# A change to a kernel

A Trainium2 kernel in raw Bass. Each change is traced through the code before it is run; then its result is given, and at the end why.

## The inputs

From the reference program:

~~~python
kernel_name = 'mk_flamingo_gated_d4_seqx_r8_20a6da'
~~~

The reference program's inputs, by name, type and shape:

~~~text
x: float32 [4, 256, 256]
ctx_1024: float32 [4, 256, 128]
fside_BxS2xS2_0: float32 [4, 256, 256]
g_xattn: float32 [4]
g_ffn: float32 [4]
L0_xattn_Wq: float32 [128, 128]
L0_xattn_bq: float32 [128]
L0_xattn_Wk: float32 [128, 128]
L0_xattn_bk: float32 [128]
L0_ffn_gate_W_packed: int32 [2048, 128]
L0_ffn_gate_scales: float32 [2048, 8]
L0_ffn_up_W_packed: int32 [2048, 128]
L0_ffn_up_scales: float32 [2048, 8]
L0_ffn_down_W_packed: int32 [256, 1024]
L0_ffn_down_scales: float32 [256, 64]
L1_ffn_Wr: float32 [16, 256]
L1_ffn_bias: float32 [16]
L1_ffn_Wg: float32 [16, 256, 128]
L1_ffn_Wu: float32 [16, 256, 128]
L1_ffn_Wd: float32 [16, 128, 256]
L1_ffn_sWg: float32 [256, 128]
L1_ffn_sWu: float32 [256, 128]
L1_ffn_sWd: float32 [128, 256]
L2_xattn_Wq: float32 [256, 256]
L2_xattn_bq: float32 [256]
L2_xattn_Wk: float32 [128, 256]
L2_xattn_bk: float32 [256]
L2_xattn_Wv: float32 [128, 256]
L2_xattn_bv: float32 [256]
L2_xattn_Wkv_dca: float32 [128, 512]
L2_xattn_bkv_dca: float32 [512]
L2_xattn_qn_w: float32 [16]
L2_xattn_qn_b: float32 [16]
L2_xattn_kn_w: float32 [16]
L2_xattn_kn_b: float32 [16]
L2_xattn_kn_dca_w: float32 [16]
L2_xattn_kn_dca_b: float32 [16]
L2_xattn_Wo: float32 [256, 256]
L2_xattn_bo: float32 [256]
L2_ffn_ln_w: float32 [256]
L2_ffn_ln_b: float32 [256]
L2_ffn_W1: float32 [1024, 256]
L2_ffn_b1: float32 [1024]
L2_ffn_W2: float32 [256, 1024]
L2_ffn_b2: float32 [256]
L3_xattn_in_proj_w: float32 [256, 128]
L3_xattn_conv_w: float32 [256, 1, 4]
L3_xattn_conv_b: float32 [256]
L3_xattn_x_proj_w: float32 [40, 256]
L3_xattn_dt_proj_w: float32 [256, 8]
L3_xattn_dt_proj_b: float32 [256]
L3_xattn_A_log: float32 [256, 16]
L3_xattn_D: float32 [256]
L3_ffn_gate_w: float32 [8, 256]
L3_ffn_gate_proj: float32 [8, 176, 256]
L3_ffn_up_proj: float32 [8, 176, 256]
L3_ffn_down_proj: float32 [8, 256, 176]
~~~

## The kernel

This version passes the check below. Parts that the changes do not touch are left out, as marked.

~~~python
from contextlib import ExitStack
import concourse.bass as bass
from concourse import mybir
P = 128
B, S, D, C = 4, 256, 256, 128
T = B * S
NT = T // P
KD = D // P
HALF = T // 2
TPH = HALF // P
LN_EPS = 1e-5
ROUND = 12582912.0
ALU = mybir.AluOpType
ACT = mybir.ActivationFunctionType
AX = mybir.AxisListType
# ... lines 16 to 25 left out
        self.eng, self.sem, self.n = eng, sem, 0
    def mark(self, ins):
        ins.then_inc(self.sem, 1)
        self.n += 1
    def settle(self):
        self.eng.wait_ge(self.sem, self.n)
    def link(self, ins):
        self.mark(ins)
        self.settle()
def build(nc, a, out):
    with ExitStack() as ctx:
        def sb(name, shape, dt=F32):
            return ctx.enter_context(nc.sbuf_tensor(name, shape, dt))
        s_out = ctx.enter_context(nc.semaphore("out_stored"))
        held = []
        def sem(name):
            held.append(nc.alloc_semaphore(name=name))
            return held[-1]
# ... lines 44 to 49 left out
        ps = ctx.enter_context(nc.psum_tensor("ps", [P, 8, 512], F32))
# ... lines 51 to 53 left out
        hT = sb("hT", [P, KD, T])
        ctxT = sb("ctxT", [P, T])
# ... lines 56 to 70 left out
        regA = sb("regA", [P, 12288])
        g8 = sb("g8", [P, 8])
        rt3, rt7 = sb("rt3", [P, KD, 16]), sb("rt7", [P, KD, 8])
# ... lines 74 to 79 stand in the diff
        high = ExitStack()
        regC = high.enter_context(nc.sbuf_tensor("regC", [P, WORDS_C], F32, side="right"))
        class Arena:
            def __init__(self, *regs):
                self.regs = [[r, 0, r.shape[1]] for r in regs]
            def take(self, shape, dt=F32):
                n = 1
                for s in shape:
                    n *= s
                words = n if dt in (F32, I32, U32) else (n + 1) // 2
                words = (words + 7) // 8 * 8
                for r in self.regs:
                    if r[1] + words <= r[2]:
                        v = r[0][:, r[1]:r[1] + (n if dt in (F32, I32, U32) else n // 2)]
                        r[1] += words
                        break
                else:
                    raise ValueError(f"arena full for {shape}: {[(q[1], q[2]) for q in self.regs]}")
                if dt != F32:
                    v = v.bitcast(dt)
                if len(shape) > 1:
                    names = "abcde"[:len(shape)]
                    v = v.rearrange(f"p ({' '.join(names)}) -> p {' '.join(names)}",
                                    **{k: s for k, s in zip(names[1:], shape[1:])})
                return v
# ... lines 105 to 109 left out
        def norm_on_vector(dve, v, s_var, s_sd, s_h, interleave=False, src=x, dst=h):
# ... lines 111 to 129 left out
        def turn_on_tensor(pe, src, bank0, s_src, src_at, s_turned, dst_psum=None, idn=None, after=None):
# ... lines 131 to 141 left out
        def turned(bank, pt=None):
# ... lines 143 to 273 left out
        NST, DTR, TAPS = 16, 8, 4
# ... lines 275 to 277 left out
        cw = arS.take([KD, TAPS + 3])
# ... lines 279 to 288 left out
        def stage1():
# ... lines 290 to 328 left out
            with nc.Block("stage1") as block:
# ... lines 330 to 392 left out
                    def row(g, j):
                        hf, n = divmod(g, NST)
                        if g == 0:
                            pe.wait_ge(s_max, KD)
                        else:
                            pe.wait_ge((s_bu, s_hc)[j], g)
                        r = j * NST + n
                        nc.tensor.matmul(ps[:, 6 + j, :], selb[0:3 * NBC, r:r + 1].broadcast_to([3 * NBC, P]),
                                         bcs[0:3 * NBC, hf * HALF:(hf + 1) * HALF],
                                         start=True, stop=True).then_inc((s_b, s_c)[j], 1)
# ... lines 403 to 472 left out
                def _(dve):
# ... lines 474 to 530 left out
                    def scan_group(g):
# ... lines 532 to 546 left out
                        for k in range(KD):
                            ins = nc.vector.tensor_tensor(hc[:, g % 2, k, :], hs[:, k, :], ps[:, 7, :], ALU.mult)
# ... lines 549 to 836 left out
        s_w3, s_w7 = (ctx.enter_context(nc.semaphore(n)) for n in ("w3_loaded", "w7_loaded"))
        NE3, NE7, F7 = 16, 8, 176
        KD_SLOTS = 2 * T
        NC3 = NE3 + 1
        UW3, NB3 = 4 * P + D, (KD_SLOTS + NE3 * (P - 1)) // P
        W3 = regB[:, 0:NC3 * UW3]
# ... lines 843 to 914 left out
        def turn_w5(pe, wq5, s_wq, s_wqT):
# ... lines 916 to 921 left out
            for k in range(FF // P):
                for o in range(KD):
                    c0 = (k % 4) * D + o * P
# ... lines 925 to 927 left out
        def keep_w5(act, s_wqT):
            act.wait_ge(s_wqT, 1)
# ... lines 930 to 935 stand in the diff
            fsize = [min(P, F - i * P) for i in range(FT)]
            GU = 2 * F
            DOWN = KD * GU
            NG, NY = 4, 4
            NR = 2 * NT
            lg, ex = ar.take([NT, E]), ar.take([NT, E])
            top, idx, idf, wk = ar.take([NT, 8]), ar.take([NT, 8], U32), ar.take([NT, 2]), ar.take([NT, 2])
            col = ar.take([3, NT])
            oh = ar.take([2, NT, E])
            both = ar.take([NT, E], BF16)
# ... lines 946 to 959 left out
            xg = ar.take([NG, D])
# ... lines 961 to 964 left out
            yk = ar.take([2, NT, D])
# ... lines 966 to 971 stand in the diff
                 "var sd h hTp hT v lg ein exp hrow unit both rank tokr ohr inv eb rid "
                 "xTp xT gu sil itm iTp iT y yo x").split())
            s_got = [sem(f"{tag}_got{i}") for i in range(NG)]
            s_st = [sem(f"{tag}_stored{i}") for i in range(NY)]
# ... lines 976 to 990 stand in the diff
                    if store:
# ... lines 992 to 994 left out
                                         x[:, hf * TPH:(hf + 1) * TPH, :]).then_inc(s_out, 16)
# ... lines 996 to 1001 stand in the diff
                        if b >= NG:
                            pool.wait_ge(s_xTp, b - NG + 1)
                        nc.gpsimd.indirect_dma_start(xg[:, b % NG, :], None, h_rows,
                                                     bass.IndirectOffsetOnAxis(rowid[:, b:b + 1], 0)).then_inc(s_got[b % NG], 16)
# ... lines 1006 to 1015 left out
                def _(act):
# ... lines 1017 to 1036 left out
                    for i in range(NB + 1):
                        if i < NB:
                            keep_x(i)
                        if i >= 1:
# ... lines 1041 to 1047 stand in the diff
                    turn_on_tensor(pe, h, 2, s_h, lambda t: t + 1, s_hTp)
                    pe.wait_ge(s_hT, NT // 2)
# ... lines 1050 to 1057 left out
                    flat = both.rearrange("p t e -> p (t e)")
# ... lines 1059 to 1111 left out
                    for i in range(NB + NS + 3):
# ... lines 1113 to 1118 left out
                            gate_up(i - 1, at[i - 1])
                        if 2 <= i <= NB + NS + 1:
# ... lines 1121 to 1126 stand in the diff
                def _(dve):
                    v = Steps(dve, s_v)
                    norm_on_vector(dve, v, s_var, s_sd, s_h)
# ... lines 1130 to 1135 stand in the diff
                        v.link(nc.vector.tensor_tensor(lg, psl, bias[:, :].unsqueeze(1).broadcast_to([P, NT, E]), ALU.add))
                        v.link(nc.vector.tensor_reduce(col[:, 0, :], lg, AX.X, ALU.max))
                        nc.vector.tensor_tensor(lg, lg, over(col[:, 0, :]), ALU.subtract).then_inc(s_ein, 1)
# ... lines 1139 to 1191 left out
                    for k in range(2):
                        o = slice(k * NT, (k + 1) * NT)
                        ins = nc.vector.tensor_tensor(tokr[:, o, 1, :], ohb[:, o, :],
# ... lines 1195 to 1230 left out
                    for i in range(1, NB + NS + 3):
# ... lines 1232 to 1235 left out
                        if i >= 3:
                            if i - 3 < NB:
                                keep_rows(i - 3)
                            else:
# ... lines 1240 to 1246 stand in the diff
                        v.link(nc.vector.scalar_tensor_tensor(x[:, t, :], yk[:, 0, t, :], wk[:, t, 0:1], x[:, t, :],
                                                              ALU.mult, ALU.add))
# ... lines 1249 to 1326 stand in the diff
                            sp.wait_ge(s_lhc, g - 1)
                        for j in range(2):
                            sp.dma_start(rows_l[:, g % 2, j, :], bc_rows[j * NST + n, HALF:T].partition_broadcast(P)
# ... lines 1330 to 1377 stand in the diff
                        pool.wait_ge(s_lhc, g + 1)
                        if g >= 1:
                            pool.wait_ge(s_ly, 16 * g)
                        nc.gpsimd.dma_start(yssm[:, :, HALF:T], hcl[:, g % 2], accum_op=ALU.add).then_inc(s_ly, 16)
                    pool.wait_ge(s_ly, 16 * NLATE)
# ... lines 1383 to 1416 stand in the diff
                            act.wait_ge(s_pv, NH // 2 * (b - 1))
                        dst = (k4T, q4T, q4T)[i]
                        blks = slice(hf * NBLK // 2, (hf + 1) * NBLK // 2)
                        nc.scalar.copy(flat(dst[:, b % 2, blks]), flat(ps[:, 2 * hf:2 * hf + 2, :])).then_inc(s_Te, 1)
# ... lines 1421 to 1425 left out
                    def evacuate_values(j):
                        act.wait_ge(s_pv, j + 1)
                        if j >= 2:
                            act.wait_ge(s_pt, j - 1)
                        nc.scalar.copy(pvT[0:VW, j % 2, :], ps[0:VW, 6 + j % 2, :]).then_inc(s_pe, 1)
                    def late_decays(g):
# ... lines 1432 to 1438 stand in the diff
                            src = dt_late[:, k, :].rearrange("p (b l) -> p b l", b=2)[:, :, 1:S]
                            nc.scalar.activation(dAl[:, g % 2, k, :, 1:S], src, ACT.Exp,
                                                 scale=alog_late[:, k, n:n + 1]).then_inc(s_ldA, 1)
# ... lines 1442 to 1459 left out
                    for i in range(4):
                        act.wait_ge(s_oP, i + 1)
# ... lines 1462 to 1493 stand in the diff
                            for t in range(2):
                                c0 = (blk % 2) * S + t * P
                                m = nc.tensor.transpose(ps[:, blk // 2, c0:c0 + P],
                                                        flat(src[:, b % 2, t])[:, blk * P:(blk + 1) * P], ident[:, :])
                        m.then_inc(s_T, 1)
                    def maximum_scores(b, g):
# ... lines 1500 to 1502 left out
                        for i in range(4):
                            hd = h0 + i
# ... lines 1505 to 1509 left out
                    def prepare(b, slot):
# ... lines 1511 to 1519 left out
                        elif MAX0 <= slot < MAX0 + 8:
                            if slot == MAX0:
                                pe.wait_ge(s_Te, 6 * b + 4)
                            maximum_scores(b, slot - MAX0)
                        elif slot == TM:
                            pe.wait_ge(s_qm, b + 1)
# ... lines 1526 to 1531 stand in the diff
                            pe.wait_ge(s_p, n - 1)
                        r = slice(HC * (hd % 2), HC * (hd % 2) + KA)
# ... lines 1534 to 1537 left out
                        m.then_inc(s_s2, 1)
                    def values(n):
# ... lines 1540 to 1547 stand in the diff
                            m = nc.tensor.matmul(ps[0:VW, 6 + j % 2, (n % 2) * S:(n % 2 + 1) * S], vaug[:, 2 * b + kt, hd, :],
                                                 prob[:, n % 4, kt * S:(kt + 1) * S], start=kt == 0, stop=kt == 1)
                        if n % 2:
                            m.then_inc(s_pv, 1)
                    def turn_values(j):
                        pe.wait_ge(s_pe, j + 1)
                        for i in range(4):
# ... lines 1555 to 1562 stand in the diff
                            if b >= 0:
                                if n + 1 < NHB and slot + 1 < NH:
                                    scores(n + 1)
                                values(n)
                                if n >= 2 and n % 2 == 0:
# ... lines 1568 to 1577 stand in the diff
                        for k in range(KD):
                            m = nc.tensor.matmul(ps[:, 4 + t // 2, (t % 2) * D:(t % 2 + 1) * D], hT[:, k, t * P:(t + 1) * P],
                                                 wo[:, k, :], start=k == 0, stop=k == KD - 1)
                        if t % 2:
                            m.then_inc(s_fin, 1)
                @block.vector
# ... lines 1584 to 1624 stand in the diff
                        for src, pad, lo, his, s_done in (
                                (kview, kpad, HD, (0, 2 * HD), s_kp), (groups(q), qpad, 2 * HD, (0, HD), s_qp))[which:which + 1]:
                            dst = pad[:, b % 2].rearrange("p t g d -> p (t g) d").bitcast(F32R)
                            sv = src[:, 2 * b * NH:2 * (b + 1) * NH, :]
                            for c0 in his:
                                v.mark(nc.vector.tensor_copy(dst[:, :, c0:c0 + HD], sv))
                            v.settle()
                            nc.vector.tensor_tensor(dst[:, :, lo:lo + HD], sv, dst[:, :, 0:HD].bitcast(F32),
                                                    ALU.subtract).then_inc(s_done, 1)
                    def maxima(b, g):
# ... lines 1635 to 1637 left out
                        dst = nm[:, b % 2, t, h0:h0 + 4, :].rearrange("p (c j) d -> p j c d", j=2)
# ... lines 1639 to 1658 left out
                    def late_step(g, step):
                        wide = lambda j: rows_l[:, g % 2, j, :].unsqueeze(1).broadcast_to([P, KD, HALF])
# ... lines 1661 to 1675 left out
                        else:
# ... lines 1677 to 1687 stand in the diff
                            n = b * NH + slot
# ... lines 1689 to 1694 left out
                            if n in late_at:
# ... lines 1696 to 1702 stand in the diff
                            if b + 2 < B and step == 1:
                                affine_heads(b + 2)
                            if b + 2 < B and step == 2 and b >= 0:
                                dve.wait_ge(s_T, 3 * (b + 1))
                            if b + 2 < B and step in ((2, 3) if b >= 0 else (1,)):
# ... lines 1708 to 1713 stand in the diff
                        v.link(nc.vector.tensor_tensor(q[:, 2 * i:2 * i + 2, :], ps[:, 4 + i, :].rearrange("p (t n) -> p t n", t=2),
                                                       bo.unsqueeze(1).broadcast_to([P, 2, D]), ALU.add))
# ... lines 1716 to 1863 left out
        with (nc.sbuf_tensor("k4T", [P, 2, NBLK, S], F32R) as k4T,
              nc.sbuf_tensor("q4T", [P, 2, NBLK, S], F32R) as q4T,
              nc.sbuf_tensor("regD", [P, WORDS_B - 4 * NBLK * S], F32) as regD):
            stage4(k4T, q4T, regD)
        regB = low.enter_context(nc.sbuf_tensor("regB2", [P, WORDS_B], F32))
# ... lines 1869 to 1943 left out
~~~

## The check

Each version is built for the chip and then run in the instruction-level simulator with its race detector on. The run must end, and the outputs must be finite and agree with the reference within bounds. A version can fail by a data race, a semaphore race, a deadlock, NaN or inf, wrong values, a read of memory that it has not written, or a refusal by the build. The simulator fills memory that was never written with NaN and refuses most reads of bytes that still belong to an earlier tile. The race detector takes semaphore waits and drains, with what follows from them, as order. Queue order serves between TensorE's matmuls and transposes, except in the row-tile case below; on another engine it does not order a compute instruction's write after an earlier compute instruction's read, whatever the distance. It also counts as data races, when nothing orders them, two engines on one PSUM bank and 32-partition quadrant, reads included; two matmuls from different row tiles of one tiling mode into one bank and quadrant; and two Pool instructions in which different Q7 cores both read or both write the same 16 partitions, the cores being counted from each operand's start partition. A wait on an engine's compute instruction covers its earlier compute instructions. Most reads of SBUF or PSUM bytes last written under another tensor's name are refused, padding included.

## Change 1, to the kernel above

~~~diff
--- before.py
+++ after.py
@@ -74,6 +74,8 @@
         h_rows = nc.dram_tensor("h_rows", (T, D), F32).ap()
         y_rows = nc.dram_tensor("y_rows", (31 * P, D), F32).ap()
         bias3 = sb("bias3", [P, 16])
+        qn, kn, mask = sb("qn", [P, 2, 16]), sb("kn", [P, 2, 2, 16]), sb("mask4", [P, 2, 2])
+        bvc = sb("bvc", [P, 2, KD])
         WORDS_B = WORDS_C = 13056
         low = ExitStack()
         regB = low.enter_context(nc.sbuf_tensor("regB", [P, WORDS_B], F32))
@@ -930,6 +932,67 @@
             nc.scalar.copy(W1q[:, :, :], psb[:, 2:4, 0:FF])
             act.wait_ge(s_wqT, 2)
             nc.scalar.copy(W2q[:, :, :].rearrange("p (b k) n -> p b (k n)", b=2), psb[:, 4:6, 0:FF])
+        s_w4 = ctx.enter_context(nc.semaphore("w4_loaded"))
+        NH, HD, NDCA = 16, 16, 16
+        HPAD, EPS4 = 2 * HD, 1e-6
+        NMAIN = S - NDCA
+        NG4 = 2 * NH
+        kv = regC[:, 0:NT * D].rearrange("p (t n) -> p t n", t=NT)
+        HELD4 = 4688
+        REST_C = slice(NT * D, WORDS_C - HELD4)
+        held4 = Arena(regC[:, WORDS_C - HELD4:])
+        wkv4, bkv4 = held4.take([2, 2 * D]), held4.take([2, 2 * D])
+        wq4 = held4.take([3, D])
+        bq4 = wq4[:, 2, :]
+        wk4 = held4.take([2, D])
+        ctxm, ctxd = held4.take([B, P]), held4.take([B, P])
+        mean4 = held4.take([3, 3 * NH])
+        st4, dev4 = held4.take([2, NG4]), held4.take([B, NG4])
+        LOADS4 = 12 + 16
+        heads = lambda w: w.rearrange("p t (g d) -> p (t g) d", d=HD)
+        keys_of = lambda w: w.rearrange("p t (g d) -> p (t g) d", d=HPAD)[:, :, 0:HD]
+        def load_w4(sp):
+            row = lambda nm, n: a[nm].partition_broadcast(n)
+            for dst, src in ((wkv4[:, 0, :], a["q4_wkv"]), (wkv4[:, 1, :], a["q4_wdca"]), (wq4[:, 0:2, :], a["q4_wq"]),
+                             (bkv4[:, 0, :], row("q4_bkv", P)), (bkv4[0:NMAIN - P, 1, :], row("q4_bkv", NMAIN - P)),
+                             (bkv4[NMAIN - P:P, 1, :], row("q4_bdca", NDCA)), (bq4, row("q4_bq", P)),
+                             (mask[:, :, :], a["q4_mask"]), (qn[:, :, :], row("q4_qn", P)), (kn[:, 0], row("q4_kn", P)),
+                             (kn[0:NMAIN - P, 1], row("q4_kn", NMAIN - P)), (kn[NMAIN - P:P, 1], row("q4_kd", NDCA))):
+                sp.dma_start(dst, src).then_inc(s_w4, 16)
+        def load_bv4(sp):
+            for j, nm in enumerate(("q4_bkv", "q4_bdca")):
+                cols = a[nm].rearrange("(k g two d) -> two g d k", k=KD, two=2, d=HD)[1]
+                for g in range(P // HD):
+                    sp.dma_start(bvc[g * HD:(g + 1) * HD, j, :], cols[g], allow_slow_non_contiguous=True).then_inc(s_w4, 16)
+        def split_context(pool, s_ctx):
+            c = ctxT[:, :].rearrange("p (b two n) -> p b two n", two=2, n=P)[:, :, 1, :]
+            nc.gpsimd.tensor_copy(ctxm[:, :, 0:NMAIN - P], c[:, :, 0:NMAIN - P]).then_inc(s_ctx, 1)
+            nc.gpsimd.memset(ctxm[:, :, NMAIN - P:P], 0.0).then_inc(s_ctx, 1)
+            nc.gpsimd.memset(ctxd[:, :, 0:NMAIN - P], 0.0).then_inc(s_ctx, 1)
+            nc.gpsimd.tensor_copy(ctxd[:, :, NMAIN - P:P], c[:, :, NMAIN - P:P]).then_inc(s_ctx, 1)
+        def center_weights(dve, v, s_cw):
+            dve.wait_ge(s_w4, 16 * LOADS4)
+            parts = ((keys_of(wkv4), heads(wk4)), (keys_of(bkv4), keys_of(bkv4)), (heads(wq4), heads(wq4)))
+            for i, (w, _) in enumerate(parts):
+                v.mark(nc.vector.tensor_reduce(mean4[:, i, 0:w.shape[1]], w, AX.X, ALU.add))
+            v.settle()
+            for i, (w, _) in enumerate(parts):
+                m = mean4[:, i, 0:w.shape[1]]
+                v.mark(nc.vector.tensor_scalar(m, m, 1.0 / HD, None, ALU.mult))
+            v.settle()
+            for i, (w, dst) in enumerate(parts):
+                n = w.shape[1]
+                nc.vector.tensor_tensor(dst, w, mean4[:, i, 0:n].unsqueeze(2).broadcast_to([P, n, HD]),
+                                        ALU.subtract).then_inc(s_cw, 1)
+        def project_keys(pe, b, s_k4):
+            for j in range(2):
+                o = ps[:, 6 + b % 2, j * D:(j + 1) * D]
+                if j == 0:
+                    m = nc.tensor.matmul(o, ctxT[:, 2 * b * P:(2 * b + 1) * P], wk4[:, 0, :], start=True, stop=True)
+                else:
+                    nc.tensor.matmul(o, ctxm[:, b, :], wk4[:, 0, :], start=True, stop=False)
+                    m = nc.tensor.matmul(o, ctxd[:, b, :], wk4[:, 1, :], start=False, stop=True)
+            m.then_inc(s_k4, 1)
         def sparse_moe(tag, E, F, NB, W, WE, router, gate_col, s_weights, loads, ar, shared=False, bias=None,
                        with_w5=False, store=False):
             FT = -(-F // P)
@@ -966,6 +1029,9 @@
             if with_w5:
                 raw5, wq5, tmp5, am5 = ar.take([2, KD * FF]), ar.take([2, KD * FF], BF16), ar.take([QW]), ar.take([3, QW // BLK])
                 s_wq, s_wqT = sem(f"{tag}_wq"), sem(f"{tag}_wqT")
+                s_ctx, s_cw, s_k4, s_k4e, s_k4b, s_k4q, s_k4v, s_k4s = (
+                    sem(f"{tag}_keys_" + n) for n in "ctx cw mm kept bias sq var root".split())
+                sq4 = xg.rearrange("p n d -> p (n d)").rearrange("p (n d) -> p n d", n=2)
             NS = NT if shared else 0
             (s_var, s_sd, s_h, s_hTp, s_hT, s_v, s_lg, s_ein, s_exp, s_hrow, s_unit, s_both, s_rank, s_tokr, s_ohr, s_inv, s_eb, s_rid,
              s_xTp, s_xT, s_gu, s_sil, s_itm, s_iTp, s_iT, s_y, s_yo, s_x) = (sem(f"{tag}_" + n) for n in (
@@ -976,15 +1042,19 @@
             s_yk = [sem(f"{tag}_yk{i}") for i in range(NT)]
             over = lambda v: v.unsqueeze(2).broadcast_to([P, NT, E])
             xrows = out.rearrange("b (h p) d -> p (b h) d", p=P)
+            KEYS_AT = [NB + 1 + 2 * b for b in range(B)]
             with nc.Block(tag) as block:
                 @block.sync
                 def _(sp):
                     if with_w5:
+                        load_w4(sp)
                         load_w5(sp, raw5)
                     for i in range(2):
                         sp.wait_ge(s_h, NT // 2 * (i + 1))
                         sp.dma_start(h_rows.rearrange("(t p) d -> p t d", p=P)[:, i * NT // 2:(i + 1) * NT // 2, :],
                                      h[:, i * NT // 2:(i + 1) * NT // 2, :]).then_inc(s_hrow, 16)
+                    if with_w5:
+                        load_bv4(sp)
                     for b in range(NB):
                         sp.wait_ge(s_yo, b + 1)
                         sp.dma_start(y_rows[b * P:(b + 1) * P, :], yo[:, b % NY, :]).then_inc(s_st[b % NY], 16)
@@ -996,6 +1066,8 @@
                         sp.wait_ge(s_out, 32)
                 @block.gpsimd
                 def _(pool):
+                    if with_w5:
+                        split_context(pool, s_ctx)
                     pool.wait_ge(s_hrow, 32)
                     pool.wait_ge(s_rid, 1)
                     for b in range(NB):
@@ -1041,7 +1113,21 @@
                             silu(i - 1)
                     for u in range(NB, NB + NS):
                         silu(u)
+                        if with_w5 and u in KEYS_AT:
+                            b = KEYS_AT.index(u)
+                            act.wait_ge(s_k4, b + 1)
+                            nc.scalar.copy(kv[:, 2 * b:2 * b + 2, :].rearrange("p t n -> p (t n)"),
+                                           ps[:, 6 + b % 2, :]).then_inc(s_k4e, 1)
                     if with_w5:
+                        for b in range(B):
+                            act.wait_ge(s_k4b, b + 1)
+                            if b >= 2:
+                                act.wait_ge(s_k4v, b - 1)
+                            nc.scalar.activation(sq4[:, b % 2, :], kv[:, 2 * b:2 * b + 2, :].rearrange("p t n -> p (t n)"),
+                                                 ACT.Square).then_inc(s_k4q, 1)
+                        for b in range(B):
+                            act.wait_ge(s_k4v, b + 1)
+                            nc.scalar.activation(dev4[:, b, :], dev4[:, b, :], ACT.Sqrt).then_inc(s_k4s, 1)
                         keep_w5(act, s_wqT)
                 @block.tensor
                 def _(pe):
@@ -1121,6 +1207,15 @@
                             turn_hidden(i - 2)
                         if i >= 3:
                             down(i - 3, at[i - 3])
+                        if with_w5 and i - 3 in KEYS_AT:
+                            b = KEYS_AT.index(i - 3)
+                            if b == 0:
+                                pe.wait_ge(s_ctx, 4)
+                                pe.wait_ge(s_cw, 3)
+                                pe.wait_ge(s_yo, NB)
+                            elif b >= 2:
+                                pe.wait_ge(s_k4e, b - 1)
+                            project_keys(pe, b, s_k4)
                     if with_w5:
                         turn_w5(pe, wq5, s_wq, s_wqT)
                 @block.vector
@@ -1130,6 +1225,8 @@
                     nc.vector.tensor_scalar(tri[:, :], iota[:, :], pcol[:, 0:1], None, ALU.is_gt).then_inc(s_unit, 1)
                     nc.vector.memset(ones[:, :], 1.0).then_inc(s_unit, 1)
                     nc.vector.memset(unit, 1.0).then_inc(s_unit, 1)
+                    if with_w5:
+                        center_weights(dve, v, s_cw)
                     dve.wait_ge(s_lg, 1)
                     psl = ps[:, 6, 0:NT * E].rearrange("p (t e) -> p t e", e=E)
                     if shared:
@@ -1240,7 +1337,33 @@
                                 add_shared(i - 3)
                         if with_w5:
                             quantize_w5(dve, v, i, raw5, wq5, tmp5, am5, s_wq)
+                    def key_biases(b):
+                        dve.wait_ge(s_k4e, b + 1)
+                        k_ = heads(kv[:, 2 * b:2 * b + 2, :])
+                        nc.vector.tensor_tensor(k_, k_, keys_of(bkv4), ALU.add).then_inc(s_k4b, 1)
+                    def key_variances(b):
+                        dve.wait_ge(s_k4q, b + 1)
+                        v.link(nc.vector.tensor_reduce(st4[:, b % 2, :], sq4[:, b % 2, :].rearrange("p (g d) -> p g d", d=HD),
+                                                       AX.X, ALU.add))
+                        nc.vector.tensor_scalar(dev4[:, b, :], st4[:, b % 2, :], 1.0 / HD, EPS4, ALU.mult,
+                                                ALU.add).then_inc(s_k4v, 1)
+                    def scale_keys(b):
+                        dve.wait_ge(s_k4s, b + 1)
+                        dve.wait_ge(s_k4q, b + 1)
+                        v.link(nc.vector.reciprocal(dev4[:, b, :], dev4[:, b, :]))
+                        k_ = heads(kv[:, 2 * b:2 * b + 2, :])
+                        v.link(nc.vector.tensor_tensor(k_, k_, dev4[:, b, :].unsqueeze(2).broadcast_to([P, NG4, HD]), ALU.mult))
+                    def affine_keys(b):
+                        k_ = kv[:, 2 * b:2 * b + 2, :].rearrange("p t (g d) -> p t g d", d=HD)
+                        for row, op in ((0, ALU.mult), (1, ALU.add)):
+                            v.link(nc.vector.tensor_tensor(k_, k_, kn[:, :, row, :].unsqueeze(2).broadcast_to([P, 2, NH, HD]), op))
                     for t in range(NT):
+                        if with_w5:
+                            for step in (key_biases, key_variances, scale_keys)[t // 2:t // 2 + 1]:
+                                step(2 * (t % 2))
+                                step(2 * (t % 2) + 1)
+                            if t == NT - 2:
+                                affine_keys(0)
                         dve.wait_ge(s_yk[t], 32)
                         if shared:
                             dve.wait_ge(s_x, t + 1)
@@ -1249,78 +1372,56 @@
                         nc.vector.scalar_tensor_tensor(x[:, t, :], yk[:, 1, t, :], wk[:, t, 1:2], x[:, t, :],
                                                        ALU.mult, ALU.add).then_inc(s_x, 1)
         def stage3():
-            sparse_moe("stage3", NE3, P, NB3, W3, UW3, rt3, 5, s_w3, 7, Arena(regA, regC), shared=True, bias=bias3,
+            sparse_moe("stage3", NE3, P, NB3, W3, UW3, rt3, 5, s_w3, 7, Arena(regA, regC[:, REST_C]), shared=True, bias=bias3,
                        with_w5=True)
-        NH, HD, NDCA = 16, 16, 16
-        HPAD = 2 * HD
-        SCALE4, EPS4 = HD ** -0.5, 1e-6
-        NMAIN = S - NDCA
+        SCALE4 = HD ** -0.5
         VW = 2 * (HD + 1)
         HC, KS, KA = 64, 3 * HD, 3 * HD + 4
         HPB = P // HC
         NBLK = NH // HPB
         def stage4(k4T, q4T, regD):
-            ar = Arena(regA, regD, regC)
+            ar = Arena(regA, regD, regC[:, NT * D:WORDS_C - 7 * T])
             qpad, kpad = ar.take([2, 2, NH, HC]), ar.take([2, 2, NH, HC])
-            kv = ar.take([NT, 2 * D])
             q = ar.take([NT, D])
             NG = 2 * NH
-            late = ar.take([7 * T])
+            late = regC[:, WORDS_C - 7 * T:]
             dAl = late[:, 0:2 * T].rearrange("p (r k b l) -> p r k b l", r=2, k=KD, b=2)
             rows_l = late[:, 2 * T:4 * T].rearrange("p (r j n) -> p r j n", r=2, j=2)
             dBl = late[:, 4 * T:5 * T].rearrange("p (k n) -> p k n", k=KD)
             hcl = late[:, 5 * T:7 * T].rearrange("p (r k n) -> p r k n", r=2, k=KD)
-            early = Arena(late)
+            early = Arena(late[:, 0:7 * T - HELD4])
             sq = early.take([2, NG * HD])
             vaug = ar.take([NT, NH, VW])
             prob = ar.take([4, 2 * S])
-            wq, wkv, wdca, wo = early.take([KD, D]), early.take([2 * D]), early.take([2 * D]), ar.take([KD, D])
-            ctxm, ctxd = early.take([B, P]), early.take([B, P])
-            bkv = early.take([2, 2 * D])
-            bq, bo = early.take([D]), ar.take([D])
-            qn, kn = ar.take([2, HD]), ar.take([2, 2, HD])
-            mask = ar.take([2, 2])
-            st = early.take([3, 2, NG])
-            dev = ar.take([B, 2, NG])
+            wo, bo = ar.take([KD, D]), ar.take([D])
+            st = early.take([2, NG])
+            dev = ar.take([B, NG])
             rz = ar.take([8])
             pvT = ar.take([2, 2 * S])
             nm = ar.take([2, 2, NH, 2])
             o = h
             part = cnt1[:, :].rearrange("p (c d) -> p c d", d=HD)
-            (s_var, s_sd, s_h, s_hTp, s_hT, s_wk, s_w, s_v, s_q, s_qe, s_kv, s_kve, s_kb, s_qv, s_qs, s_sqi, s_sq, s_kp, s_qp, s_T, s_Te,
-             s_s1, s_mx, s_qm, s_s2, s_p, s_pv, s_pe, s_pt, s_o, s_oP, s_oT, s_fin, s_ctx, s_va) = (
-                sem("s4_" + n) for n in ("var sd h hTp hT wk w v q qe kv kve kb qv qs sqi sq kp qp T Te s1 mx qm s2 p pv pe pt o oP oT "
-                                         "fin ctx va").split())
+            (s_var, s_sd, s_h, s_hTp, s_hT, s_bo, s_w, s_v, s_q, s_qe, s_vmm, s_vp, s_qv, s_qs, s_sq, s_kp, s_qp, s_T, s_Te,
+             s_s1, s_mx, s_qm, s_s2, s_p, s_pv, s_pe, s_pt, s_o, s_oP, s_oT, s_fin, s_va) = (
+                sem("s4_" + n) for n in ("var sd h hTp hT bo w v q qe vmm vp qv qs sq kp qp T Te s1 mx qm s2 p pv pe pt o oP oT "
+                                         "fin va").split())
             s_lrow = [sem(f"s4_late_rows{i}") for i in range(2)]
             s_ldA, s_lbu, s_lscan, s_lhc, s_ly, s_lzero = (sem("s4_late_" + n) for n in "dA bu scan hc y zero".split())
             groups = lambda w: w.rearrange("p t (g d) -> p (t g) d", d=HD)
-            kview = kv.rearrange("p t (g d) -> p (t g) d", d=HPAD)[:, :, 0:HD]
+            kview = groups(kv)
             wide = lambda c: c.unsqueeze(2).broadcast_to([P, NG, HD])
             NHB = B * NH
-            NSET, NVB = 2 + 8 + 4, 4
+            NSET, NVB = 1 + 2 + 8 + 4, 3
             TK, TQ, MAX0, TM = 0, 2, 4, 13
             def flat(v):
                 return v.rearrange("p a b -> p (a b)")
             with nc.Block("stage4") as block:
                 @block.sync
                 def _(sp):
-                    sp.dma_start(wkv, a["q4_wkv"]).then_inc(s_wk, 16)
-                    sp.dma_start(wdca, a["q4_wdca"]).then_inc(s_wk, 16)
-                    sp.dma_start(mask, a["q4_mask"]).then_inc(s_w, 16)
-                    sp.dma_start(wq, a["q4_wq"]).then_inc(s_w, 16)
-                    row = lambda nm: a[nm].partition_broadcast(P)
-                    sp.dma_start(bkv[:, 0, :], row("q4_bkv")).then_inc(s_w, 16)
-                    sp.dma_start(bkv[0:NMAIN - P, 1, :], a["q4_bkv"].partition_broadcast(NMAIN - P)).then_inc(s_w, 16)
-                    sp.dma_start(bkv[NMAIN - P:P, 1, :], a["q4_bdca"].partition_broadcast(NDCA)).then_inc(s_w, 16)
-                    sp.dma_start(bq, row("q4_bq")).then_inc(s_w, 16)
-                    sp.dma_start(bo, row("q4_bo")).then_inc(s_w, 16)
-                    sp.dma_start(qn, row("q4_qn")).then_inc(s_w, 16)
-                    sp.dma_start(kn[:, 0], row("q4_kn")).then_inc(s_w, 16)
-                    sp.dma_start(kn[0:NMAIN - P, 1], a["q4_kn"].partition_broadcast(NMAIN - P)).then_inc(s_w, 16)
-                    sp.dma_start(kn[NMAIN - P:P, 1], a["q4_kd"].partition_broadcast(NDCA)).then_inc(s_w, 16)
+                    sp.dma_start(bo, a["q4_bo"].partition_broadcast(P)).then_inc(s_w, 16)
                     sp.dma_start(wo, a["q4_wo"]).then_inc(s_w, 16)
                     sp.wait_ge(s_qs, B)
-                    sp.wait_ge(s_kb, 3 * B)
+                    sp.wait_ge(s_vp, NVB * B)
                     for g in range(NLATE):
                         n = NST - NLATE + g
                         if g >= 2:
@@ -1330,48 +1431,20 @@
                                          ).then_inc(s_lrow[g % 2], 16)
                 @block.gpsimd
                 def _(pool):
-                    c = ctxT[:, :].rearrange("p (b two n) -> p b two n", two=2, n=P)[:, :, 1, :]
-                    nc.gpsimd.tensor_copy(ctxm[:, :, 0:NMAIN - P], c[:, :, 0:NMAIN - P]).then_inc(s_ctx, 1)
-                    nc.gpsimd.memset(ctxm[:, :, NMAIN - P:P], 0.0).then_inc(s_ctx, 1)
-                    nc.gpsimd.memset(ctxd[:, :, 0:NMAIN - P], 0.0).then_inc(s_ctx, 1)
-                    nc.gpsimd.tensor_copy(ctxd[:, :, NMAIN - P:P], c[:, :, NMAIN - P:P]).then_inc(s_ctx, 1)
+                    nc.gpsimd.memset(vaug[:, 0::2, :, HD + 1:2 * HD + 1], 0.0).then_inc(s_va, 1)
                     for v_ in (qpad, kpad):
                         nc.gpsimd.memset(v_.rearrange("p a t g d -> p (a t g) d")[:, :, KS:HC], 0.0).then_inc(s_va, 1)
-                    pool.wait_ge(s_va, 2)
-                    pool.wait_ge(s_w, 16 * 12)
+                    pool.wait_ge(s_va, 3)
                     for t in range(2):
                         for j in range(4):
                             ones = kpad[:, :, t, :, KS + j]
                             nc.gpsimd.tensor_scalar(ones, ones, mask[:, t, j % 2:j % 2 + 1], None, ALU.add).then_inc(s_va, 1)
-                    pool.wait_ge(s_va, 10)
+                    pool.wait_ge(s_va, 11)
                     for par in range(2):
                         for j in range(2):
                             c0 = j * (HD + 1) + HD
                             ones = kpad[:, 0, par, :, KS + j].unsqueeze(1).broadcast_to([P, NT // 2, NH])
                             nc.gpsimd.tensor_copy(vaug[:, par::2, :, c0], ones).then_inc(s_va, 1)
-                    def add_biases(b):
-                        for t in (2 * b, 2 * b + 1):
-                            pool.wait_ge(s_kve, t + 1)
-                            nc.gpsimd.tensor_tensor(kv[:, t, :], kv[:, t, :], bkv[:, t % 2, :], ALU.add).then_inc(s_kb, 1)
-                        pool.wait_ge(s_qe, b + 1)
-                        nc.gpsimd.tensor_tensor(q[:, 2 * b:2 * b + 2, :], q[:, 2 * b:2 * b + 2, :],
-                                                bq.unsqueeze(1).broadcast_to([P, 2, D]), ALU.add).then_inc(s_kb, 1)
-                    def place_values(b):
-                        pool.wait_ge(s_kb, 3 * (b + 1))
-                        for t in (2 * b, 2 * b + 1):
-                            for j in range(2):
-                                mk = mask[:, t % 2, j:j + 1]
-                                src = kv[:, t, :].rearrange("p (g d) -> p g d", d=HPAD)[:, :, HD:HPAD]
-                                c0 = j * (HD + 1)
-                                nc.gpsimd.tensor_scalar(vaug[:, t, :, c0:c0 + HD], src, mk, None,
-                                                        ALU.mult).then_inc(s_va, 1)
-                    add_biases(0)
-                    add_biases(1)
-                    place_values(0)
-                    add_biases(2)
-                    add_biases(3)
-                    for b in range(1, B):
-                        place_values(b)
                     pool.wait_ge(s_qs, B)
                     nc.gpsimd.memset(dAl[:, :, :, :, 0:1].rearrange("p r k b l -> p (r k b) l"), 0.0).then_inc(s_lzero, 1)
                     for g in range(NLATE):
@@ -1383,34 +1456,31 @@
                 @block.scalar
                 def _(act):
                     norm_on_scalar(act, s_var, s_sd)
-                    def keep_kv(t):
-                        act.wait_ge(s_kv, t + 1)
-                        nc.scalar.copy(kv[:, t, :], ps[:, t % 4, :]).then_inc(s_kve, 1)
-                    def keep_q(b):
-                        act.wait_ge(s_q, b + 1)
-                        nc.scalar.copy(flat(q[:, 2 * b:2 * b + 2, :]), ps[:, 4 + b, :]).then_inc(s_qe, 1)
+                    def keep_values(b):
+                        act.wait_ge(s_vmm, b + 1)
+                        for t in (2 * b, 2 * b + 1):
+                            src = ps[:, b, (t % 2) * D:(t % 2 + 1) * D].rearrange("p (g d) -> p g d", d=HD)
+                            for j in range(1 + t % 2):
+                                c0 = j * (HD + 1)
+                                nc.scalar.activation(vaug[:, t, :, c0:c0 + HD], src, ACT.Copy,
+                                                     scale=mask[:, t % 2, j:j + 1]).then_inc(s_vp, 1)
                     def squares(b):
-                        act.wait_ge(s_sqi, 2 * b + 2)
-                        for i, src in enumerate((kview, groups(q))):
-                            nc.scalar.activation(sq[:, i, :].rearrange("p (g d) -> p g d", d=HD),
-                                                 src[:, NG * b:NG * (b + 1), :], ACT.Square).then_inc(s_sq, 1)
+                        act.wait_ge(s_qe, b + 1)
+                        if b >= 2:
+                            act.wait_ge(s_qv, b - 1)
+                        nc.scalar.activation(sq[:, b % 2, :], flat(q[:, 2 * b:2 * b + 2, :]), ACT.Square).then_inc(s_sq, 1)
                     def roots(b):
                         act.wait_ge(s_qv, b + 1)
-                        nc.scalar.activation(dev[:, b], st[:, 0], ACT.Sqrt).then_inc(s_qs, 1)
-                    keep_kv(0)
-                    keep_kv(1)
+                        nc.scalar.activation(dev[:, b], st[:, b % 2], ACT.Sqrt).then_inc(s_qs, 1)
+                    keep_values(0)
+                    keep_values(1)
                     for i in range(NT // 2):
                         act.wait_ge(s_hTp, i + 1)
                         nc.scalar.copy(hT[:, :, i * 2 * P:(i + 1) * 2 * P], turned(4 + i)).then_inc(s_hT, 1)
-                        if i == 0:
-                            keep_q(0)
-                    for b in range(1, B):
-                        keep_kv(2 * b)
-                        keep_kv(2 * b + 1)
-                        keep_q(b)
-                        if b == 1:
-                            squares(0)
-                            roots(0)
+                    squares(0)
+                    keep_values(2)
+                    keep_values(3)
+                    roots(0)
                     def evacuate(b, i, hf):
                         act.wait_ge(s_T, 3 * b + i + 1)
                         if i == 0 and b >= 2:
@@ -1432,7 +1502,6 @@
                         n = NST - NLATE + g
                         if g == 0:
                             act.wait_ge(s_qs, B)
-                            act.wait_ge(s_kb, 3 * B)
                         if g >= 2:
                             act.wait_ge(s_lscan, g - 1)
                         for k in range(KD):
@@ -1462,32 +1531,38 @@
                         nc.scalar.copy(hT[:, :, i * 2 * P:(i + 1) * 2 * P], turned(i)).then_inc(s_oT, 1)
                 @block.tensor
                 def _(pe):
-                    def project_kv(t):
-                        if t >= 4:
-                            pe.wait_ge(s_kve, t - 3)
-                        if t % 2 == 0:
-                            m = nc.tensor.matmul(ps[:, t % 4, :], ctxT[:, t * P:(t + 1) * P], wkv, start=True, stop=True)
-                        else:
-                            nc.tensor.matmul(ps[:, t % 4, :], ctxm[:, t // 2, :], wkv, start=True, stop=False)
-                            m = nc.tensor.matmul(ps[:, t % 4, :], ctxd[:, t // 2, :], wdca, start=False, stop=True)
-                        m.then_inc(s_kv, 1)
+                    def project_v(b):
+                        vcols = lambda i: wkv4[:, i, :].rearrange("p (g d) -> p g d", d=HPAD)[:, :, HD:HPAD]
+                        for t in (2 * b, 2 * b + 1):
+                            o_ = ps[:, b, (t % 2) * D:(t % 2 + 1) * D]
+                            if t % 2 == 0:
+                                m = nc.tensor.matmul(o_, ctxT[:, t * P:(t + 1) * P], vcols(0), start=True, stop=True)
+                            else:
+                                nc.tensor.matmul(o_, ctxm[:, b, :], vcols(0), start=True, stop=False)
+                                m = nc.tensor.matmul(o_, ctxd[:, b, :], vcols(1), start=False, stop=True)
+                        m.then_inc(s_vmm, 1)
                     def project_q(b):
                         pe.wait_ge(s_hT, b + 1)
                         for t in (2 * b, 2 * b + 1):
                             for k in range(KD):
                                 m = nc.tensor.matmul(ps[:, 4 + b, (t % 2) * D:(t % 2 + 1) * D],
-                                                     hT[:, k, t * P:(t + 1) * P], wq[:, k, :], start=k == 0, stop=k == KD - 1)
+                                                     hT[:, k, t * P:(t + 1) * P], wq4[:, k, :], start=k == 0, stop=k == KD - 1)
                         m.then_inc(s_q, 1)
-                    pe.wait_ge(s_wk, 32)
-                    project_kv(0)
-                    pe.wait_ge(s_ctx, 4)
-                    project_kv(1)
+                    def project_value_bias():
+                        pe.wait_ge(s_w, 32)
+                        pe.wait_ge(s_Te, 6 * B)
+                        for j in range(2):
+                            for k in range(KD):
+                                m = nc.tensor.matmul(ps[:, 0, 0:D], bvc[:, j, k:k + 1].broadcast_to([P, P]), wo[:, k, :],
+                                                     start=j == 0 and k == 0, stop=j == 1 and k == KD - 1)
+                        m.then_inc(s_bo, 1)
+                    project_v(0)
+                    project_v(1)
                     turn_on_tensor(pe, h, 4, s_h, lambda t: t + 1, s_hTp)
-                    pe.wait_ge(s_w, 16 * 12)
                     project_q(0)
+                    project_v(2)
+                    project_v(3)
                     for b in range(1, B):
-                        project_kv(2 * b)
-                        project_kv(2 * b + 1)
                         project_q(b)
                     def turn_heads(src, b):
                         for blk in range(NBLK):
@@ -1526,6 +1601,8 @@
                             turn_heads(qpad, b)
                     def scores(n):
                         b, hd = divmod(n, NH)
+                        if n == 0:
+                            pe.wait_ge(s_qe, B)
                         if hd == 0:
                             pe.wait_ge(s_Te, 6 * b + 6)
                         if n >= 2:
@@ -1540,8 +1617,8 @@
                         b, hd = divmod(n, NH)
                         j = n // 2
                         pe.wait_ge(s_p, n + 1)
-                        if hd == 0:
-                            pe.wait_ge(s_va, NSET + NVB * (b + 1))
+                        if n == 0:
+                            pe.wait_ge(s_va, NSET)
                         if n % 2 == 0 and j >= 2:
                             pe.wait_ge(s_o, j - 1)
                         for kt in range(2):
@@ -1555,8 +1632,7 @@
                             m = nc.tensor.transpose(ps[:, 6 + j % 2, i * VW:(i + 1) * VW],
                                                     pvT[0:VW, j % 2, i * P:(i + 1) * P], ident[0:VW, 0:VW])
                         m.then_inc(s_pt, 1)
-                    pe.wait_ge(s_kve, NT)
-                    pe.wait_ge(s_qe, 4)
+                    pe.wait_ge(s_vp, NVB * B)
                     for b in range(-1, B):
                         for slot in range(NH):
                             n = b * NH + slot
@@ -1568,10 +1644,13 @@
                                     turn_values(n // 2 - 1)
                             if b + 1 < B:
                                 prepare(b + 1, slot)
+                            elif slot == 2:
+                                project_value_bias()
                         if b + 1 < B:
                             scores((b + 1) * NH)
                     turn_values(NHB // 2 - 1)
                     pe.wait_ge(s_o, NHB // 2)
+                    pe.wait_ge(s_bo, 2)
                     turn_on_tensor(pe, o, 0, None, None, s_oP)
                     pe.wait_ge(s_oT, 4)
                     for t in range(NT):
@@ -1584,41 +1663,32 @@
                 def _(dve):
                     v = Steps(dve, s_v)
                     norm_on_vector(dve, v, s_var, s_sd, s_h)
-                    dve.wait_ge(s_w, 16 * 12)
                     dve.wait_ge(s_va, NSET)
-                    def both(b):
-                        return [(i, src[:, NG * b:NG * (b + 1), :]) for i, src in enumerate((kview, groups(q)))]
-                    def center_heads(b):
-                        dve.wait_ge(s_kb, 3 * (b + 1))
-                        if b >= 1:
-                            dve.wait_ge(s_qv, b)
-                        for i, src in both(b):
-                            v.mark(nc.vector.tensor_reduce(st[:, 1, i, :], src, AX.X, ALU.add))
-                        v.settle()
-                        v.link(nc.vector.tensor_scalar(st[:, 2], st[:, 1], 1.0 / HD, None, ALU.mult))
-                        for i, src in both(b):
-                            nc.vector.tensor_tensor(src, src, wide(st[:, 2, i, :]), ALU.subtract).then_inc(s_sqi, 1)
+                    def queries(b):
+                        return groups(q)[:, NG * b:NG * (b + 1), :]
+                    def keep_queries(b):
+                        dve.wait_ge(s_q, b + 1)
+                        nc.vector.tensor_tensor(q[:, 2 * b:2 * b + 2, :], ps[:, 4 + b, :].rearrange("p (t n) -> p t n", t=2),
+                                                bq4.unsqueeze(1).broadcast_to([P, 2, D]), ALU.add).then_inc(s_qe, 1)
                     def variances(b):
-                        dve.wait_ge(s_sq, 2 * b + 2)
-                        v.link(nc.vector.tensor_reduce(st[:, 1].rearrange("p a g -> p (a g)"),
-                                                       sq.rearrange("p a (g d) -> p (a g) d", d=HD), AX.X, ALU.add))
-                        if b >= 1:
-                            dve.wait_ge(s_qs, b)
-                        nc.vector.tensor_scalar(st[:, 0], st[:, 1], 1.0 / HD, EPS4, ALU.mult, ALU.add).then_inc(s_qv, 1)
+                        dve.wait_ge(s_sq, b + 1)
+                        if b >= 2:
+                            dve.wait_ge(s_qs, b - 1)
+                        v.link(nc.vector.tensor_reduce(st[:, b % 2], sq[:, b % 2].rearrange("p (g d) -> p g d", d=HD),
+                                                       AX.X, ALU.add))
+                        nc.vector.tensor_scalar(st[:, b % 2], st[:, b % 2], 1.0 / HD, EPS4, ALU.mult, ALU.add).then_inc(s_qv, 1)
                     def scale_heads(b):
                         dve.wait_ge(s_qs, b + 1)
-                        dve.wait_ge(s_sqi, 2 * b + 2)
+                        dve.wait_ge(s_qe, b + 1)
                         v.link(nc.vector.reciprocal(dev[:, b], dev[:, b]))
-                        for i, src in both(b):
-                            v.mark(nc.vector.tensor_tensor(src, src, wide(dev[:, b, i, :]), ALU.mult))
-                        v.settle()
+                        v.link(nc.vector.tensor_tensor(queries(b), queries(b), wide(dev[:, b]), ALU.mult))
                     def affine_heads(b):
-                        keys = kv[:, 2 * b:2 * b + 2, :].rearrange("p t (g d) -> p t g d", d=HPAD)[:, :, :, 0:HD]
-                        queries = both(b)[1][1]
+                        keys = kv[:, 2 * b:2 * b + 2, :].rearrange("p t (g d) -> p t g d", d=HD)
                         for row, op in ((0, ALU.mult), (1, ALU.add)):
-                            v.mark(nc.vector.tensor_tensor(keys, keys, kn[:, :, row, :].unsqueeze(2)
-                                                           .broadcast_to([P, 2, NH, HD]), op))
-                            v.mark(nc.vector.tensor_tensor(queries, queries, qn[:, row, :].unsqueeze(1)
+                            if b >= 1:
+                                v.mark(nc.vector.tensor_tensor(keys, keys, kn[:, :, row, :].unsqueeze(2)
+                                                               .broadcast_to([P, 2, NH, HD]), op))
+                            v.mark(nc.vector.tensor_tensor(queries(b), queries(b), qn[:, row, :].unsqueeze(1)
                                                            .broadcast_to([P, NG, HD]), op))
                             v.settle()
                     def pads(b, which):
@@ -1677,11 +1747,11 @@
                             dve.wait_ge(s_lscan, g + 1)
                             nc.vector.tensor_tensor(hcl[:, g % 2], hcl[:, g % 2], wide(1), ALU.mult).then_inc(s_lhc, 1)
                     late_at = {head: (g, step) for g, at in enumerate(LATE) for step, head in enumerate(at)}
-                    center_heads(0)
+                    pads(0, 0)
+                    keep_queries(0)
                     variances(0)
                     scale_heads(0)
                     affine_heads(0)
-                    pads(0, 0)
                     pads(0, 1)
                     for b in range(-1, B):
                         for slot in range(NH):
@@ -1696,7 +1766,7 @@
                                 late_step(*late_at[n])
                             if b == -1 and slot in (0, 1, 12, 13, 14, 15):
                                 c = 1 + max(0, slot - 10) // 2
-                                (center_heads, variances)[slot % 2](c)
+                                (keep_queries, variances)[slot % 2](c)
                             step = slot - (12 if b >= 0 else 2)
                             if b + 2 < B and step == 0:
                                 scale_heads(b + 2)
@@ -1708,6 +1778,9 @@
                                 for which in ((step - 2,) if b >= 0 else (0, 1)):
                                     pads(b + 2, which)
                     normalize(NHB // 2 - 1)
+                    dve.wait_ge(s_bo, 1)
+                    v.link(nc.vector.tensor_tensor(bo, ps[:, 0, 0:D], bo, ALU.add))
+                    dve.sem_inc(s_bo, 1)
                     for i in range(4):
                         dve.wait_ge(s_fin, i + 1)
                         xb = x[:, 2 * i:2 * i + 2, :]
~~~

### Trace

1. The hunks in order.
 - Setup: adds `qn`, `kn`, `mask`, `bvc`, outside the arenas.
 - Before `sparse_moe`: adds `kv` (regC words 0..2047), the 4688-word `held4`, `load_w4`, `load_bv4`, `split_context`, `center_weights`, and `project_keys` (PSUM banks 6/7).
 - `sparse_moe`: adds the `keys_*` semaphores, `sq4` over `xg`, and `KEYS_AT`. Sync, Pool, ACT, PE and DVE all gain key work.
 - `stage3`: the arena becomes regA plus `regC[:, REST_C]`.
 - `stage4`: new arena order; values by `keep_values`; queries by `keep_queries`; value bias through `wo` in bank 0; new counts `s_vp`, `s_va`, `s_bo`, `s_qe`.

2. Does `held4` fit? wkv4 1024, bkv4 1024, wq4 768, wk4 512, ctxm 512, ctxd 512, mean4 144, st4 64, dev4 128. The sum is 4688 words, equal to HELD4. REST_C is 2048..8368 and touches neither `kv` nor held4.
 Stage 4: regA takes qpad 4096 + kpad 4096 + q 2048 + prob 2048 = 12288. regD has 13056 - 8192 = 4864 and takes vaug 4352 + wo 512 = 4864. regC 2048..5888 takes bo, dev, rz, pvT and nm, 1544 words. Early: 1024 + 64 of 2480. All of these fit. The stage 3 total needs left-out sizes.

3. Loads. `load_w4` issues 12 and `load_bv4` 2 * 8 = 16; LOADS4 = 28, and `dve.wait_ge(s_w4, 16 * LOADS4)` waits for 448. `load_bv4` comes after `sp.wait_ge(s_h, ...)`, and `s_h` is produced by `norm_on_vector`, ahead of `center_weights` on DVE. No cycle there. Shapes: `keys_of(wkv4)` is [P,32,16], `heads(wk4)` [P,32,16], `heads(wq4)` [P,48,16], and mean4 rows hold 48.

4. Key products in PSUM. `project_keys(b)` writes bank 6 + b%2. For b = 2 it waits `s_k4e` >= 1, for b = 3 >= 2, so each bank is evacuated before reuse. Batch 0 waits `s_ctx` 4, `s_cw` 3 and `s_yo` NB, and batch 1 follows it on PE. The banks of the shared `down` calls are in left-out lines.

5. Where do PE and ACT meet over these products? `KEYS_AT = [NB + 1 + 2 * b ...]`, so NB+1, NB+3, NB+5, NB+7.
 ACT: `for u in range(NB, NB + NS): silu(u)`, then, for u in KEYS_AT, `act.wait_ge(s_k4, b + 1)`. Its stream is silu(NB), silu(NB+1), wait s_k4 >= 1, copy, silu(NB+2), and so on.
 PE: `if with_w5 and i - 3 in KEYS_AT:` after `down(i - 3, at[i - 3])`. For b = 0, i = NB+4. NS = NT = 8, so this trip exists, the loop running to NB+10.

6. What does PE run before `project_keys(0)`? Trip i = NB+4 issues `gate_up(NB+3)`, then, since NB+4 <= NB+9, `turn_hidden(NB+2)`, then `down(NB+1)`, then the key product. Does `turn_hidden(NB+2)` need something ACT has yet to do? The semaphore chain is named gu, sil, itm, iTp, iT, y: gate and up product, silu, intermediate product, its transpose, the evacuation, the down product. The hidden rows of unit NB+2 are formed from its silu, so the transpose waits on work behind silu(NB+2). The body of `turn_hidden` is left out; the printed unit numbers on both engines run over 0..NB+NS-1, so they count the same units.

7. Can ACT reach silu(NB+2) first? Its stream after silu(NB+1) is the wait for `s_k4` >= 1. The only increment is `m.then_inc(s_k4, 1)` inside `project_keys`, called from PE trip NB+4, behind `turn_hidden(NB+2)`. The Trainium skill's PSUM page says ScalarE's queue is strict FIFO, and its TensorE page says matmuls stay in program order, so neither can step over its wait. ACT waits for PE's key product; PE waits for DVE's intermediate; DVE waits for ACT's silu(NB+2). The circle is closed, with no dependence on timing.

8. Could an offset in the earlier ACT loop break it? There, trip i does `keep_x(i)` and `silu(i - 1)`, ending at i = NB with silu(NB-1); the second loop starts at unit NB. So no silu runs ahead. The middle trip b = 1 has the same form: ACT stops after silu(NB+3), PE would need unit NB+4 turned. The last, b = 3, has ACT past silu(NB+7) and no later unit, so that one alone would close.

9. The DVE tail in stage 3: biases at t = 0, 1, variances at t = 2, 3, scaling at t = 4, 5, `affine_keys(0)` at t = 6. ACT's square for b = 2 waits `s_k4v` >= 1 and the reduce into st4 waits on that square, so reuse of sq4 and st4 is ordered.

10. Stage 4 counts. Pool: 1 + 2 = 3, + 8 = 11, + 4 = 15, equal to NSET = 15. `keep_values` gives 1 + 2 = 3 per batch, 12 in all = NVB * B. The even-tile second-group columns 17..32 are zeroed by Pool, while ACT fills only columns 0..15 there.

11. Reuse of held4 by the late buffers: rows_l waits `s_vp` 12, so wkv4 is read out. wq4 is read by PE before `s_q` 4, which DVE waits for in `keep_queries(3)`. bq4's read is followed by `s_qe`, ACT's square and `s_sq`, which DVE waits for. `s_bo` goes to 1 from PE, then 2 from DVE after its own wait of 1, so no increments compete.

12. Weighing: space, load counts and stage 4 counts close; bank use of the shared `down` is undecided from the printed lines. The circle of steps 5 to 7 is met in stage 3 on every schedule. The forecast is a hang on `s_k4` for batch 0, with the body of `turn_hidden` an unprinted link.

Verdict before the run: it deadlocks (chance of passing: 10 in 100).

### Result

The version deadlocked.

~~~text
DeadlockException: Deadlock detected!
simulate(): machine quiescent with 6 timeline(s) still parked — deadlock:
  Core 0: PE waits for DVE, DVE waits for ACT, ACT waits for PE.
  Core 0: PE is stuck at I-3878 (EventSemaphore, just before kernel.py:1182): stage3_itm (Sem228) is 33 and must be >= 34. DVE I-4508 (TensorTensor, kernel.py:1309) would add 1, but comes 1 instruction after I-4507, where DVE is stuck; 5 more instructions would add to it.
  Core 0: DVE is stuck at I-4507 (EventSemaphore, just before kernel.py:1309): stage3_sil (Sem227) is 33 and must be >= 34. ACT I-2515 (Activation, kernel.py:1108) would add 1, but comes 2 instructions after I-2512, where ACT is stuck; 5 more instructions would add to it.
  Core 0: ACT is stuck at I-2512 (TensorCopy, kernel.py:1119): stage3_keys_mm (Sem200) is 0 and must be >= 1. PE I-3888 (Matmult, kernel.py:994) would add 1, but comes 7 instructions after I-3878, where PE is stuck; 3 more instructions would add to it.
  Core 0: PL is stuck at I-4667 (EventSemaphore, just after kernel.py:1082): barrier_Pool_Activation_PE_DVE_SP_gather (Sem96) is 1 and must be >= 4. ACT I-4658 (Drain, just after kernel.py:934) would add 1, but comes 30 instructions after I-2512, where ACT is stuck; 22 more instructions would add to it.
  Core 0: SP is stuck at I-4665 (EventSemaphore, just after kernel.py:1060): barrier_Pool_Activation_PE_DVE_SP_release (Sem97) is 0 and must be >= 1. PL I-4668 (EventSemaphore, just before kernel.py:48) would add 4, but comes 1 instruction after I-4667, where PL is stuck; 5 more instructions would add to it.
~~~

## Trying a fix

Steps 5 to 7 hold. With NB3 = 31, PE's `stage3_itm` 34 is unit NB + 2's product; `stage3_sil` 33 stops DVE, and `stage3_keys_mm` 0 holds ACT after silu(NB + 1). The key product must come one trip earlier; this also serves the last batch.

~~~diff
--- before.py
+++ after.py
@@ -1208,6 +1208,6 @@
                         if i >= 3:
                             down(i - 3, at[i - 3])
-                        if with_w5 and i - 3 in KEYS_AT:
-                            b = KEYS_AT.index(i - 3)
+                        if with_w5 and i - 2 in KEYS_AT:
+                            b = KEYS_AT.index(i - 2)
                             if b == 0:
                                 pe.wait_ge(s_ctx, 4)
~~~

Trip u + 2 turns unit u, whose silu ACT has issued before its wait, so batches 0 to 3 close at trips NB + 3 to NB + 9. The wait for `s_yo` NB likely needs DVE work only up to unit NB + 1. The risks are a shared `down` using bank 6 or 7, which left-out lines decide, and a later fault in the key tail or stage 4 that the hang hid. Printed counts there close, so passing is likelier than not. Chance of passing: 70 in 100.

The patched version passed the check.

The run confirms that the patched version ends without a race and with right values in the simulator; it was not run on a chip. The patch cures the fault, keeps every key product and adds no wait. "The key product must come one trip earlier" is too strong: ACT's copy could instead move later, with the last batch taken care of. What the forecast calls likely about `s_yo` rests on left-out lines. Nothing more needs mending in the printed lines.

## Why change 1 failed

The deciding rule: an engine cannot pass its own unmet wait. The Trainium skill's PSUM page gives strict FIFO for ScalarE and VectorE, and matmuls in program order. Before the change ACT's loop over the shared units held only `silu(u)`, so ACT waited for no product that PE places behind a later unit's hidden rows. A chip would hang too by that rule; not run.

The trace in hindsight. Steps 5 to 7 decided it and hold. Step 6 rested on the left-out body of `turn_hidden` and on semaphore names; the message confirms its wait on `stage3_itm`, and DVE's on `stage3_sil`. The bank use of the shared `down` calls (step 4) and the stage 3 space total (step 2) stayed open. The patched version moves the key products one trip earlier among those calls and leaves the space alone; its pass settles both for the check only.

To carry over. When a product is slipped into a software pipeline spread over several engines, list which unit each engine has reached at its new wait, and check that the producer's earlier instructions, in that trip and before it, need no later unit from the waiting engine.
